# A change to a kernel

A Trainium2 kernel in raw Bass. Each change is traced through the code before it is run; then its result is given, and at the end why.

## The inputs

From the reference program:

~~~python
kernel_name = 'mk_gnn_ffn_d2_gnn_r8_9377a1'
~~~

The reference program's inputs, by name, type and shape:

~~~text
x: float32 [6250, 256]
src: int32 [100000]
dst: int32 [100000]
edge_weight: float32 [100000]
L0_gnn_w_nbr: float32 [256, 256]
L0_gnn_w_own: float32 [256, 256]
L0_gnn_bias: float32 [256]
L0_ffn_Wr: float32 [256, 8]
L0_ffn_br: float32 [8]
L0_ffn_ln_g: float32 [8, 256]
L0_ffn_ln_b: float32 [8, 256]
L0_ffn_W1: float32 [8, 256, 1024]
L0_ffn_b1: float32 [8, 1024]
L0_ffn_W2: float32 [8, 1024, 256]
L0_ffn_b2: float32 [8, 256]
L1_gnn_W: float32 [3, 256, 256]
L1_gnn_b: float32 [3, 256]
L1_gnn_gamma: float32 [3, 256]
L1_gnn_beta: float32 [3, 256]
L1_ffn_W_fx: float32 [256, 512]
L1_ffn_b_fx: float32 [512]
L1_ffn_W_x: float32 [256, 512]
L1_ffn_b_x: float32 [512]
L1_ffn_W_slice: float32 [64, 64]
L1_ffn_b_slice: float32 [64]
L1_ffn_W_q: float32 [64, 64]
L1_ffn_W_k: float32 [64, 64]
L1_ffn_W_v: float32 [64, 64]
L1_ffn_W_out: float32 [512, 256]
L1_ffn_b_out: float32 [256]
L1_ffn_temperature: float32 [1, 8, 1, 1]
~~~

## The kernel

This version passes the check below. Parts that the changes do not touch are left out, as marked.

~~~python
from contextlib import ExitStack
import concourse.bass as bass
from concourse import mybir
P = 128
F32 = mybir.dt.float32
I32 = mybir.dt.int32
U32 = mybir.dt.uint32
ALU = mybir.AluOpType
ACT = mybir.ActivationFunctionType
AX = mybir.AxisListType
EPS = 1e-5
N = 6250
D = 256
KD = D // P
NT = -(-N // P)
LAST = N - (NT - 1) * P
TG = 7
NG = NT // TG
E = 100000
ET = -(-E // P)
EC = -(-ET // P)
EF = -(-E // P)
EB = 17
U = 32
NB = -(-(ET + NT - 1) // U)
STEPS = NB * U
HALF = STEPS // 2
R = 32
OH = 4
AHEAD = OH - 1
Q = 4
LOADS = 8
AW = D + 1
FAR = 1 << 27
NE = 8
HID = 1024
HJ = HID // P
# ... lines 38 to 41 left out
LAYERS = 3
# ... lines 43 to 49 left out
PAIRS = HEADS // 2
PRM = KD + KD + HJ
G = 4
EG = -(-ET // G)
HOTS, LEAD = 8, 6
F = 17
# ... lines 56 to 62 stand in the diff
PC = 7
PT = NT // PC
PIECES = F * PT
AB = 8
CELLS = F * P * NT * P
ORDER = (0, 1, 3, 4, 5, 2, 6)
MM = F * NT
# ... lines 70 to 76 stand in the diff
    return min(MM, AHEAD_MM + -(-(s - TD + 1) * (MM - AHEAD_MM) // (DENSE_END - TD)))
# ... lines 78 to 84 stand in the diff
        s = bucket_done(t + n - 1) + 3
        while min(abs(s - x) for x in taken) < 12:
            s += 1
        out.append((t, n, s))
    return sorted(out, key=lambda a: a[2]) + [(NT - 2, 2, ET + 2)]
GROUPS = batches()
FIRST = [sum(n for _, n, _ in GROUPS[:k]) for k in range(len(GROUPS) + 1)]
def group_of(t):
    return next(k for k, (a, n, _) in enumerate(GROUPS) if a <= t < a + n)
def landed(k, tiles, ring, x):
    return sum(1 for i in range(min(tiles, k // Q * Q + Q)) if i % ring // Q == x)
def build(nc, ins, out, dram):
    with ExitStack() as top:
        def sb(name, shape, dt=F32, ctx=top):
            return ctx.enter_context(nc.sbuf_tensor(name, shape, dt))
        def pb(name, ctx, shape=(P, 512), dt=F32):
            return ctx.enter_context(nc.psum_tensor(name, list(shape), dt))
        def sem(name):
            return top.enter_context(nc.semaphore(name))
        c = dict(ident=sb("ident", [P, P]), eps=sb("eps", [P, 1]), valid=sb("valid", [P, NT]), ACC=sb("ACC", [P, NT + 1, AW]),
                 mvx=sb("mvx", [P, NT, 2]), rsx=sb("rsx", [P, NT]))
        with ExitStack() as g:
            c.update(
                lane=sb("lane", [P, P], F32, g), X=sb("X", [P, NT, D], F32, g),
                ones_row=sb("ones_row", [P, NT], F32, g),
# ... lines 110 to 116 stand in the diff
            c.update(s_clear=sem("a_clear"), s_x2=sem("a_x2"), s_hd=sem("a_hd"))
            moe = dict(
                wt=sb("moe_w", [P, 2, NT], F32, g), pos=sb("moe_pos", [P, 2, NT], I32, g), inv=sb("moe_inv", [P, 2 * (NBLK + 1)], I32, g),
                put=sb("moe_put", [P, 2 * NBLK], I32, g),
                expert=sb("moe_expert", [P, NBLK + 1], I32, g), top=sb("moe_top", [P, NT, 2], F32, g),
# ... lines 122 to 133 left out
def prologue(nc, ins, dram, c, sb, pb, sem):
    with ExitStack() as ctx:
# ... lines 136 to 143 left out
        src_t = sb("src_t", [P, EC, P], I32, ctx)
        dst_t = sb("dst_t", [P, EC, P], I32, ctx)
        w_t = sb("w_t", [P, EC, P], F32, ctx)
        src_f = sb("src_f", [P, EC, P], F32, ctx)
# ... lines 148 to 153 stand in the diff
        deg_i = sb("deg_i", [P, 2, TD], I32, ctx)
        same = sb("same", [P, TD], F32, ctx)
# ... lines 156 to 162 stand in the diff
        firsts = sb("firsts", [P, P], F32, ctx)
        ones = sb("ones_a", [P, P], F32, ctx)
        bad = sb("bad", [P, 7], F32, ctx)
# ... lines 166 to 169 left out
        pH, pB = pb("pH_a", ctx), pb("pB_a", ctx)
        s_const, s_clear, s_tiles, s_flat, s_w = sem("n_const"), sem("n_clear"), sem("n_tiles"), sem("n_flat"), sem("n_w")
        s_x = [sem(f"n_x{k}") for k in range(3)]
        s_cast, s_turn, s_kept, s_took, s_head, s_chain = (sem("n_cast"), sem("n_turn"), sem("n_kept"), sem("n_took"),
# ... lines 174 to 179 left out
        rows = (E - full) // P
        rest = E - full - rows * P
# ... lines 182 to 184 left out
        def _(sp):
            def tiles(a, t):
                sp.dma_start(t[:, 0:EC - 1, :], a[0:full].rearrange("(c p e) -> p c e", p=P, e=P)).then_inc(s_tiles, 16)
                sp.dma_start(t[0:rows, EC - 1, :], a[full:full + rows * P].rearrange("(p e) -> p e", e=P)).then_inc(s_tiles, 16)
                sp.dma_start(t[rows:rows + 1, EC - 1, 0:rest], a[full + rows * P:E].rearrange("(p e) -> p e", p=1)).then_inc(s_tiles, 16)
            def flat(t, first):
                last = E - first - (P - 1) * EF
                sp.dma_start(t[0:P - 1, :], ins["dst"][first:first + (P - 1) * EF].rearrange("(p n) -> p n", n=EF)).then_inc(s_flat, 16)
                sp.dma_start(t[P - 1:P, 0:last], ins["dst"][E - last:E].rearrange("(p n) -> p n", p=1)).then_inc(s_flat, 16)
# ... lines 194 to 204 left out
            for k in range(2):
                sp.dma_start(dram["y"][k * NT * P + N:(k + 1) * NT * P, :], zero[0:NT * P - N, 0:D]).then_inc(s_tab, 16)
# ... lines 207 to 214 left out
        def _(g):
            nc.gpsimd.iota(c["lane"][:, :], [[1, P]], base=0, channel_multiplier=0,
                           allow_small_or_imprecise_dtypes=True).then_inc(s_const, 1)
            nc.gpsimd.iota(part[:, :], [[0, 1]], base=0, channel_multiplier=1,
                           allow_small_or_imprecise_dtypes=True).then_inc(s_const, 1)
            nc.gpsimd.iota(need[:, 0:NL], [[TPB * P, NL]], base=TPB * P, channel_multiplier=0,
                           allow_small_or_imprecise_dtypes=True).then_inc(s_const, 1)
            nc.gpsimd.iota(need[:, NL:NL + NH], [[TPB * P, NH]], base=(F + TPB) * P, channel_multiplier=0,
                           allow_small_or_imprecise_dtypes=True).then_inc(s_const, 1)
            nc.gpsimd.memset(c["ident"][:, :], 0.0).then_inc(s_const, 1)
            g.wait_ge(s_const, 5)
            nc.gpsimd.affine_select(out=c["ident"][:, :], in_=c["ident"][:, :], compare_op=ALU.not_equal,
                                    fill=1.0, base=0, pattern=[[-1, P]], channel_multiplier=1).then_inc(s_const, 1)
# ... lines 228 to 233 stand in the diff
            act.wait_ge(s_clear, 1)
            for g in range(NG - 1):
                act.dma_start(c["X"][:, g * TG:(g + 1) * TG, :],
                              x[g * TG * P:(g + 1) * TG * P, :].rearrange("(t p) d -> p t d", p=P)).then_inc(s_x[X_OF[g]], 16)
            act.dma_start(c["X"][:, (NG - 1) * TG:NT - 1, :],
                          x[(NG - 1) * TG * P:(NT - 1) * P, :].rearrange("(t p) d -> p t d", p=P)).then_inc(s_x[2], 16)
            act.dma_start(c["X"][0:LAST, NT - 1, :], x[(NT - 1) * P:N, :]).then_inc(s_x[2], 16)
# ... lines 241 to 247 left out
            act.activation(dcol[:, HALF_T:EC * P], pN[1][:, 0:EC * P - HALF_T], ACT.Copy).then_inc(s_kept, 1)
            act.wait_ge(s_turn, 3)
            act.activation(c["step_w"][:, 0:HALF_T], pO[0][:, :], ACT.Copy)
            act.activation(c["step_w"][:, HALF_T:ET], pO[1][:, 0:ET - HALF_T], ACT.Copy).then_inc(s_kept, 1)
# ... lines 252 to 266 left out
        def _(pe):
            pe.wait_ge(s_const, 6)
# ... lines 269 to 273 left out
            def turn(t):
# ... lines 275 to 277 left out
                if t >= 2:
                    pe.wait_ge(s_xt, t - 1)
                for k in range(KD):
# ... lines 281 to 287 stand in the diff
                if t + 1 < NT:
                    turn(t + 1)
                pe.wait_ge(s_xt, t + 1)
# ... lines 291 to 295 left out
                for n, bank in enumerate((pN[t % 2], pO[t % 2])):
# ... lines 297 to 300 left out
                if t == 2 * TG:
                    pe.wait_ge(s_chain, DOUBTS)
                    pe.matmul(pB[:, 0:1], ones[:, :], bads[:, :], start=True, stop=True).then_inc(s_head, 1)
        @block.vector
        def _(v):
            n = [0]
            def done(i):
                i.then_inc(s_chain, 1)
                n[0] += 1
            def then(i):
                done(i)
                v.wait_ge(s_chain, n[0])
# ... lines 313 to 323 left out
            def normalised(t):
                if t >= 2 * TG:
                    v.wait_ge(s_T, t - 2 * TG + 1)
                v.tensor_scalar(xn[:, t % (2 * TG), :], c["X"][:, t, :], c["mv"][:, t, 0:1], c["rs"][:, t:t + 1],
                                ALU.subtract, ALU.mult).then_inc(s_xn, 1)
            def own(t):
                v.wait_ge(s_M, t + 1)
                v.tensor_tensor(c["ACC"][:, t, 0:D], pO[t % 2][:, 0:D], c["X"][:, t, :], ALU.add).then_inc(s_own, 1)
                v.wait_ge(s_own, t + 1)
                v.tensor_tensor(c["ACC"][:, t, 0:D], c["ACC"][:, t, 0:D], bias[:, :], ALU.add)
# ... lines 334 to 350 stand in the diff
                    v.tensor_scalar(c["step_off"][:, 0:EG], head_f[:, 0, :], float(NT - 1), float(AW), ALU.min, ALU.mult)
                    v.tensor_scalar(c["mask"][:, 0, :], head_f[:, 1, :], part[:, 0:1], None, ALU.is_le)
                    v.tensor_scalar(c["mask"][:, 1, :], head_f[:, 1, :], part[:, 0:1], None, ALU.is_gt)
                elif t == 4:
                    v.wait_ge(s_flat, 96)
                    then(v.tensor_tensor(falls[:, :], now_i[:, :], next_i[:, :], ALU.is_gt))
                    v.tensor_reduce(bad[:, 0:1], falls[:, :], AX.X, ALU.add)
# ... lines 358 to 374 stand in the diff
            v.memset(dst_t[:, EC - 1, :], NT * P - 1)
            v.memset(src_t[:, EC - 1, :], 0)
            v.memset(w_t[:, EC - 1, :], 0.0)
            v.memset(now_i[96:P, :], NT * P)
            v.memset(next_i[96:P, :], NT * P)
            v.memset(c["X"][:, NT - 1, :], 0.0)
# ... lines 381 to 384 left out
            v.memset(firsts[:, :], 0.0).then_inc(s_clear, 1)
# ... lines 386 to 390 left out
            v.tensor_copy(dst_f[:, :, :], dst_t[:, :, :]).then_inc(s_cast, 1)
            v.tensor_copy(src_f[:, :, :], src_t[:, :, :]).then_inc(s_cast, 1)
# ... lines 393 to 395 left out
            v.tensor_copy(c["step_src"][:, HALF_T:ET], pT[1][:, 0:ET - HALF_T]).then_inc(s_took, 1)
# ... lines 397 to 413 left out
def sort_edges(nc, ins, dram, t, rows, own):
    BK = NT + 1
    G = EF // EB
    src_i, w_f, rec, bkt_i, bkt, mask, run, one, pos_f = (t[k] for k in (
        "src_i", "w_f", "rec", "bkt_i", "bkt", "mask", "run", "one", "pos_f"))
    pos_i, number, cnt, tot, off, before, now, stage, pW, pC, dst_i, ones = (t[k] for k in (
        "pos_i", "number", "cnt", "tot", "off", "before", "now", "stage", "pW", "pC", "dst_i", "ones"))
    s_c, s_dma, s_v, s_b, s_d = own("z_c"), own("z_dma"), own("z_v"), own("z_b"), own("z_d")
    s_cnt, s_mm, s_now, s_put = own("z_cnt"), own("z_mm"), own("z_now"), own("z_put")
    RECORDS = 9
    with nc.Block() as block:
# ... lines 425 to 437 left out
        def _(g):
# ... lines 439 to 441 left out
            nc.gpsimd.affine_select(out=before[:, :], in_=ones[:, :], compare_op=ALU.is_gt, fill=0.0,
                                    base=0, pattern=[[1, P]], channel_multiplier=-1).then_inc(s_c, 1)
# ... lines 444 to 464 left out
            def then(i):
                i.then_inc(s_v, 1)
                n[0] += 1
                v.wait_ge(s_v, n[0])
# ... lines 469 to 508 left out
    with nc.Block() as block:
        @block.sync
        def _(sp):
# ... lines 512 to 514 left out
            rest = E - (P - 1) * EF
# ... lines 516 to 528 left out
def general_lists(nc, ins, dram, c, sb, pb):
    held = []
    def own(name):
# ... lines 532 to 534 left out
    rest = E - full * EF
# ... lines 536 to 538 left out
    with ExitStack() as ctx:
        BK = NT + 1
        t = dict(
# ... lines 542 to 547 left out
            mask=sb("mask_o", [P, EF], F32, ctx),
# ... lines 549 to 566 left out
def step_lists(nc, dram, c, sb, pb, own):
    full = (EC - 1) * P * P
    rows = (E - full) // P
    rest = E - full - rows * P
    with ExitStack() as ctx:
# ... lines 572 to 574 left out
        src_f = sb("src_f_p", [P, EC, P], F32, ctx)
        dst_f = sb("dst_f_p", [P, EC, P], F32, ctx)
# ... lines 577 to 588 left out
        s_const = own("p_const")
# ... lines 590 to 595 left out
        s_mm = own("p_mm")
# ... lines 597 to 601 left out
        def heads(a, t, shift):
# ... lines 603 to 665 left out
                v.tensor_tensor(c["step_dst"][:, r], tmp2[:, r], ps[2 + h][:, 0:HALF], ALU.add)
# ... lines 667 to 679 left out
def settle(eng, at=None):
    if not isinstance(at, int):
        eng.nop(nofuse=True)
def ring_tiles(r, name, sb, ctx):
    r.update(rows=sb(f"rows_{name}", [P, R, AW], F32, ctx), now=sb(f"now_{name}", [P, R], I32, ctx),
             hot=sb(f"hot_{name}", [P, OH, P], F32, ctx))
# ... lines 686 to 702 left out
def steps_tensor(nc, c, r, pe, psum, width, layer, bodies=(0, NB), between=None):
    scaled = isinstance(layer, int) and layer == 0
    with pe.Fori(*bodies) as i:
        landed = [pe.snap((layer * NB + i) * (16 * Q * U // R) + 16 * Q * (n + 1)) for n in range(U // R)]
# ... lines 707 to 723 left out
    def hot(s, slot):
        v.tensor_scalar(r["hot"][:, slot, :], c["lane"][:, :], c["step_dst"][:, bass.ds(s, 1)], None,
                        ALU.is_equal).then_inc(r["s_hot"], 1)
# ... lines 727 to 746 left out
            v.tensor_tensor(a, psum[u % OH][:, 0:width], a, ALU.add).then_inc(r["s_add"], 1)
# ... lines 748 to 753 left out
        landed = [act.snap((layer * NB + i) * (16 * Q * U // R) + 16 * Q * (n + 1)) for n in range(U // R)]
# ... lines 755 to 794 left out
    offs = None
    def hot(k):
        v.tensor_scalar(r["hots"][:, k % HOTS, :], c["lane"][:, :], c["step_dst"][:, k:k + 1], None,
                        ALU.is_equal).then_inc(r["s_hot"], 1)
# ... lines 799 to 814 left out
def bucket_offsets(nc, c, g, n):
    _, offs = nc.values_load_multi_w_load_instructions(
        c["step_off"][0:1, g:g + n], engines=(mybir.EngineType.DVE,), min_val=0, max_val=AW * (NT - 1),
        skip_runtime_bounds_check_because="prologue() keeps every group's bucket within 0 and NT - 1")
    return offs
def add_group(c, v, bank, g, off, width):
    acc = c["ACC"][:, :, :].rearrange("p t d -> p (t d)")
    for k, lanes in enumerate((acc[:, 0:NT * AW], acc[:, AW:(NT + 1) * AW])):
        a = lanes[:, bass.ds(off, width)]
        v.scalar_tensor_tensor(out=a, in0=bank[:, 0:width], scalar=c["mask"][:, k, g:g + 1], in1=a,
                               op0=ALU.mult, op1=ALU.add).then_inc(c["ring"]["s_add"], 1)
# ... lines 826 to 862 left out
    rows = dram["tokens"].rearrange("(t p) d -> p t d", p=P)
# ... lines 864 to 869 left out
        at = 0
# ... lines 871 to 993 left out
                    v.tensor_scalar(c["X"][:, t + k, :] if half else u1[:, k, :], source(t, k, half), mv[:, k, 0:1],
                                    rs[:, k:k + 1], ALU.subtract, ALU.mult).then_inc(q["x" if half else "u"], 1)
# ... lines 996 to 1013 left out
            def kept(i):
                t, n, _ = batch(i)
                v.wait_ge(q["top"], t * 2 + 2 * n)
                settle(v)
                v.tensor_copy(moe["top"][:, bass.ds(t, n), :], t8[:, 0:n, 0:2])
                v.tensor_copy(moe["idx"][:, bass.ds(t, n), :], i8[:, 0:n, 0:2])
# ... lines 1020 to 1139 left out
def place(nc, c, moe, sb, pb, sem):
    with ExitStack() as ctx:
# ... lines 1142 to 1144 left out
        before = sb("before", [P, P], F32, ctx)
# ... lines 1146 to 1159 left out
        base = sb("base", [P, NE], F32, ctx)
# ... lines 1161 to 1163 left out
        s_c, s_v, s_e, s_r, s_mm = sem("l_const"), sem("l_step"), sem("l_exp"), sem("l_gap"), sem("l_mm")
# ... lines 1165 to 1167 left out
        def _(g):
# ... lines 1169 to 1174 left out
            nc.gpsimd.affine_select(out=before[:, :], in_=ones[:, :], compare_op=ALU.is_gt, fill=0.0,
                                    base=0, pattern=[[1, P]], channel_multiplier=-1).then_inc(s_c, 1)
# ... lines 1177 to 1190 left out
            def then(ins):
                ins.then_inc(s_v, 1)
                n[0] += 1
                v.wait_ge(s_v, n[0])
# ... lines 1195 to 1246 left out
def invert(nc, c, moe, sb, pb, sem):
    COLS = SLOTS // P
    M = 2 * TG
    with ExitStack() as ctx:
        lane_i = sb("lane_i", [P, 2, NT], I32, ctx)
# ... lines 1252 to 1259 left out
        rows = sb("rows_i", [P, M, P], F32, ctx)
        cols = sb("cols_i", [P, M, COLS], F32, ctx)
        s_c, s_v, s_hot, s_mm = sem("i_const"), sem("i_v"), sem("i_hot"), sem("i_mm")
# ... lines 1263 to 1284 left out
                    v.tensor_scalar(rows[:, n, :], c["lane"][:, :], lane_f[:, k, bass.ds(t, 1)], None, ALU.is_equal)
                    v.tensor_scalar(cols[:, n, :], c["lane"][:, 0:COLS], col_f[:, k, bass.ds(t, 1)], token[:, k, bass.ds(t, 1)],
                                    ALU.is_equal, ALU.mult).then_inc(s_hot, 1)
# ... lines 1288 to 1304 left out
        def _(pe):
            def body(g):
                for n in range(M):
                    pe.wait_ge(s_hot, g * M + (n + 1))
                    first = isinstance(g, int) and g == 0 and n == 0
                    last = isinstance(g, int) and g == NG - 1 and n == M - 1
# ... lines 1311 to 1316 left out
def experts(nc, ins, dram, c, moe, sb, pb, sem):
    with ExitStack() as ctx:
# ... lines 1319 to 1333 left out
        pH = [pb(f"pH_e{k}", ctx) for k in range(HJ // 2)]
# ... lines 1335 to 1344 left out
        def pairs(eng, body):
# ... lines 1346 to 1438 left out
        def _(g):
# ... lines 1440 to 1474 left out
            for x in range(CHAINS):
                g.wait_ge(s_acc[x], 16 * (TD // CHAINS))
PLACED = 8
def dense_places(v, c, d, s_ed, s_ix):
# ... lines 1479 to 1486 left out
    v.tensor_scalar(d["aside"][:, :], d["aside"][:, :], float(CELLS), None, ALU.add).then_inc(s_ix, 1)
# ... lines 1488 to 1498 left out
    v.tensor_scalar(parts[:, 0, :], parts[:, 0, :], float(CELLS), None, ALU.min).then_inc(s_ix, 1)
    v.wait_ge(s_ix, 6)
    v.tensor_tensor(d["aside"][:, :], d["aside"][:, :], parts[:, 0, :], ALU.subtract).then_inc(s_ix, 1)
# ... lines 1502 to 1508 left out
def convolutions(nc, ins, dram, c, moe, sb, pb, sem):
    with ExitStack() as ctx:
        w = sb("w_g", [P, LAYERS, KD, D], F32, ctx)
        vec = sb("vec_g", [P, 3, LAYERS, D], F32, ctx)
        b = dict(
# ... lines 1514 to 1517 left out
            "w", "z", "stat", "mv", "sd", "rs", "zz", "z2", "z3", "xin", "T", "xt", "M", "h", "tab")}
        bank = [pb(f"bank_g{k}", ctx) for k in range(8)]
        b.update(pS=bank[0:OH], pT=bank[4:6], pM=bank[6:8])
# ... lines 1521 to 1527 stand in the diff
            with ExitStack() as own:
                b.update(z=sb("z_p", [P, TG, D], F32, own), xin=sb("xin_p", [P, TG, D], F32, own),
                         xt=sb("xt_p", [P, TG, D], F32, own))
                ring_tiles(c["ring"], "p", sb, own)
                layers_apart(nc, dram, c, b, q)
        with nc.Else():
# ... lines 1534 to 1540 stand in the diff
    for u in range(TG):
        v.bn_stats(b["stat"][:, u, :], src(u)).then_inc(q["stat"], 1)
    v.wait_ge(q["stat"], n * TG + TG)
# ... lines 1544 to 1596 left out
def combine(nc, ins, dram, c, moe, b, q, sb, sem):
    w, vec, xin, mv, rs = b["w"], b["vec"], b["xin"], b["mv"], b["rs"]
    with ExitStack() as ctx:
        got = sb("got_c", [P, 2, 2, TG, D], F32, ctx)
        s_sum = sem("c_sum")
# ... lines 1602 to 1604 left out
        def _(sp):
# ... lines 1606 to 1611 left out
            for k, name in enumerate(("L1_gnn_b", "L1_gnn_gamma", "L1_gnn_beta")):
                sp.dma_start(vec[:, k, :, :], ins[name].rearrange("(o l) d -> o l d", o=1).to_broadcast([P, LAYERS, D])).then_inc(q["w"], 16)
# ... lines 1614 to 1616 left out
            for g in range(NG):
                if g + 2 < NG:
                    sp.wait_ge(s_sum, (g + 1) * 2 * TG)
                    load(g + 2)
                tiles = slice(g * TG, (g + 1) * TG)
                sp.wait_ge(s_sum, (g + 1) * 2 * TG)
                sp.dma_start(x2[:, tiles, :], c["X"][:, tiles, :]).then_inc(c["s_x2"], 16)
                sp.wait_ge(q["h"], g * TG + TG)
                sp.dma_start(table[:, tiles, :], c["ACC"][:, tiles, 0:D]).then_inc(q["tab"], 16)
                sp.wait_ge(c["s_x2"], 16 * (g + 1))
                sp.dma_start(c["X"][:, tiles, :], c["ACC"][:, tiles, 0:D]).then_inc(c["s_hd"], 16)
# ... lines 1628 to 1639 left out
        def _(v):
            for g in range(NG):
# ... lines 1642 to 1647 left out
                        v.scalar_tensor_tensor(out=c["X"][:, t, :], in0=got[:, g % 2, k, u, :], scalar=moe["wt"][:, k, t:t + 1],
                                               in1=c["X"][:, t, :] if k else c["ACC"][:, t, 0:D],
                                               op0=ALU.mult, op1=ALU.add).then_inc(s_sum, 1)
                v.wait_ge(s_sum, g * (2 * TG) + 2 * TG)
                moments(v, b, q, g, lambda u: c["X"][:, g * TG + u, :])
                for u in range(TG):
                    v.wait_ge(q["M"], g * TG + 1)
                    v.tensor_scalar(xin[:, u, :], c["X"][:, g * TG + u, :], mv[:, u, 0:1], rs[:, u:u + 1],
                                    ALU.subtract, ALU.mult).then_inc(q["xin"], 1)
# ... lines 1657 to 1674 left out
def layers_apart(nc, dram, c, b, q):
    z, vec, mv, rs = b["z"], b["vec"], b["mv"], b["rs"]
    r = c["ring"]
    with nc.Block() as block:
        @block.sync
        def _(sp):
            sp.dma_start(c["X"][:, :, :], dram["x2"].rearrange("(t p) d -> p t d", p=P)).then_inc(c["s_x2"], 16)
            with sp.Fori(1, LAYERS) as l:
                nodes_sync(sp, dram, c, q, l)
            sp.wait_ge(q["tab"], 16 * NG * LAYERS)
# ... lines 1685 to 1693 left out
                steps_tensor(nc, c, r, pe, b["pS"], D, l)
                nodes_tensor(pe, c, b, q, l)
            steps_tensor(nc, c, r, pe, b["pS"], D, LAYERS)
        @block.scalar
        def _(act):
            with act.Fori(1, LAYERS) as l:
                nodes_scalar(act, c, b, q, l)
            with act.Fori(0, NG) as g:
                act.wait_ge(q["mv"], LAYERS * NT + g * TG + TG)
                act.activation(b["sd"][:, :], mv[:, :, 1], ACT.Sqrt, bias=c["eps"][:, 0:1]).then_inc(q["sd"], 1)
        @block.vector
        def _(v):
            def row(k, l):
                return vec[:, k, bass.ds(l, 1), :].rearrange("p o d -> p (o d)")
            def epilogue(l, g):
# ... lines 1709 to 1715 left out
                for u in range(TG):
                    v.scalar_tensor_tensor(out=z[:, u, :], in0=z[:, u, :], scalar=mv[:, u, 0:1], in1=row(1, l),
                                           op0=ALU.subtract, op1=ALU.mult).then_inc(q["z2"], 1)
# ... lines 1719 to 1722 left out
            with v.Fori(1, LAYERS) as l:
                steps_vector(nc, c, r, v, b["pS"], D, l)
                v.wait_ge(r["s_add"], (l + 1) * STEPS + OH)
# ... lines 1726 to 1730 left out
            v.wait_ge(r["s_add"], (LAYERS + 1) * STEPS + OH)
            v.wait_ge(c["s_x2"], 16 * NG + 16)
            with v.Fori(0, NG) as g:
                epilogue(LAYERS - 1, g)
                v.wait_ge(q["z3"], (LAYERS - 1) * NT + g * TG + TG)
                for u in range(TG):
                    t = g * TG + u
                    v.scalar_tensor_tensor(out=c["ACC"][:, t, 0:D], in0=z[:, u, :], scalar=0.0, in1=c["X"][:, t, :],
                                           op0=ALU.max, op1=ALU.add).then_inc(q["zz"], 1)
                result_moments(v, c, b, q, g * TG, TG)
# ... lines 1741 to 1747 stand in the diff
    BEFORE = [landed(ET, ET, R, x) for x in range(RG // Q)]
    EACH = [landed(GT, GT, RG, x) for x in range(RG // Q)]
    TAB = 16 * NG
# ... lines 1751 to 1756 stand in the diff
        @block.sync
        def _(sp):
            def piece(n):
                i, k = n % PIECES // PT, ORDER[n % PT]
                if n >= AB:
                    sp.wait_ge(d["s_used"], n - AB + 1)
                sp.dma_start(d["piece"][:, n % AB, :, :], dense_piece(dram, i, k)).then_inc(d["s_piece"][n % AB // 2], 16)
            def store(l, k):
                t, n, _ = GROUPS[k]
# ... lines 1766 to 1769 left out
            def refill(l, a, e):
                table = tables[l].rearrange("(t p) d -> p t d", p=P)
                sp.wait_ge(q["tab"], TAB + 16 * (TILES * (l - 1) + 1 + max(group_of(t) for t in range(a, e))))
                sp.dma_start(c["X"][:, a:e, :], table[:, a:e, :]).then_inc(c["s_hd"], 16)
# ... lines 1774 to 1779 left out
            loaded = 0
            for l in range(1, LAYERS + 1):
                for s in range(TD, ET):
# ... lines 1783 to 1785 left out
                    for k, (t, n, at) in enumerate(GROUPS):
                        if l < LAYERS and s == at + 21:
                            store(l, k)
                        if l == LAYERS and s == at - 12:
                            if k == 0:
                                sp.wait_ge(q["M"], LAYERS * NT + 1)
                            residual(k)
                    if l < LAYERS and s == DENSE_END + 1:
                        sp.wait_ge(d["s_used"], l * PIECES)
                        for g in ORDER[0:5]:
                            refill(l, g * PC, g * PC + PC)
                    if l < LAYERS and s == ET - 14:
                        refill(l, ORDER[5] * PC, ORDER[5] * PC + PC)
                if l < LAYERS:
                    for k, (t, n, at) in enumerate(GROUPS):
                        if at + 21 >= ET:
                            store(l, k)
                            if k == TILES - 2:
# ... lines 1804 to 1806 left out
            sp.wait_ge(q["tab"], TAB + 16 * TILES * (LAYERS - 1))
        @block.gpsimd
        def _(g):
            for l in range(1, LAYERS + 1):
                g.wait_ge(q["tab"], TAB + 16 * TILES * (l - 1))
                for i in range(GT):
                    n, s, x = ET + (l - 1) * GT + i, TD + i, i % RG
                    if i % Q == 0 and i >= RG:
                        g.wait_ge(r["s_mm"], n - RG + Q)
                    nc.gpsimd.indirect_dma_start(
                        out=d["rows"][:, x, :], out_offset=None, in_=tables[l - 1][:, :],
                        in_offset=bass.IndirectOffsetOnAxis(ap=c["step_src"][:, s:s + 1], axis=0)).then_inc(r["s_row"][x // Q], 16)
        @block.tensor
        def _(pe):
            def turns(l, k):
                _, n, _ = GROUPS[k]
# ... lines 1823 to 1839 left out
            def dense(l, first, last):
                for m in range(first, last):
# ... lines 1842 to 1848 left out
                    if x == 0 and o >= 2:
                        pe.wait_ge(d["s_sum"], o - 1)
                    if m % PC == 0 and (n % 2 == 0 or m == 0):
                        pe.wait_ge(d["s_piece"][n % AB // 2], 32 * (n // AB) + (32 if n // 2 * 2 + 1 < LAYERS * PIECES else 16))
                    mm = pe.matmul(pD[o % 2][:, 0:D], d["piece"][:, n % AB, x % PC, :], c["X"][:, ORDER[x // PC] * PC + x % PC, :],
# ... lines 1854 to 1871 stand in the diff
                            if s == at + 14:
# ... lines 1873 to 1878 stand in the diff
                            turns(l, k)
                        if at + 18 >= ET:
                            products(l, k)
        @block.scalar
        def _(act):
            for l in range(1, LAYERS + 1):
                for k, (t, n, _) in enumerate(GROUPS):
# ... lines 1886 to 1898 left out
                        act.activation(c["ACC"][:, t + u, 0:D], pM[u], ACT.Copy, scale=dinv(t + u)).then_inc(q["h"], 1)
        @block.vector
        def _(v):
# ... lines 1902 to 1909 stand in the diff
                v.tensor_tensor(c["ACC"][:, i, 0:D], pD[o % 2][:, 0:D], c["ACC"][:, i, 0:D], ALU.add).then_inc(d["s_sum"], 1)
            def sums(l, k):
                t, n, _ = GROUPS[k]
                if t < F:
                    v.wait_ge(d["s_sum"], (l - 1) * F + t + n)
                if l < LAYERS:
                    v.wait_ge(q["xin"], l * NT + FIRST[k])
                for u in range(n):
                    v.scalar_tensor_tensor(out=z[:, u, :], in0=c["ACC"][:, t + u, 0:D], scalar=dinv(t + u),
                                           in1=row(0, l), op0=ALU.mult, op1=ALU.add).then_inc(q["z"], 1)
            def stats(l, k):
                _, n, _ = GROUPS[k]
# ... lines 1922 to 1933 left out
            def gains(l, k):
                _, n, _ = GROUPS[k]
                for u in range(n):
                    v.scalar_tensor_tensor(out=z[:, u, :], in0=z[:, u, :], scalar=mv[:, u, 0:1], in1=row(1, l),
                                           op0=ALU.subtract, op1=ALU.mult).then_inc(q["z2"], 1)
# ... lines 1939 to 1962 left out
            def nodes(l, k, u):
# ... lines 1964 to 1971 left out
                elif u == 6:
                    gains(l, k)
                elif u == 7:
                    shifts(l, k)
                elif u == 9 and l == LAYERS:
                    results(l, k)
                elif u == 10 and l == LAYERS:
                    result_stats(l, k)
# ... lines 1980 to 2007 stand in the diff
                        nodes(l, k, u)
def slices(nc, ins, out, c, sb, pb, sem):
    with ExitStack() as ctx:
# ... lines 2011 to 2020 left out
def fold_weights(nc, ins, c, wc, bc, diag, sb, pb, sem):
    with ExitStack() as ctx:
# ... lines 2023 to 2033 left out
        s_zero, s_in, s_xt, s_T, s_mm, s_v = (sem("f_zero"), sem("f_in"), sem("f_xt"), sem("f_T"), sem("f_mm"), sem("f_v"))
# ... lines 2035 to 2048 left out
        def _(g):
            nc.gpsimd.affine_select(out=c["X"][:, NT - 1, :], in_=c["X"][:, NT - 1, :], compare_op=ALU.is_ge,
                                    fill=0.0, base=LAST - 1, pattern=[[0, D]], channel_multiplier=-1)
            nc.gpsimd.affine_select(out=c["mvx"][:, NT - 1, :], in_=c["mvx"][:, NT - 1, :], compare_op=ALU.is_ge,
                                    fill=0.0, base=LAST - 1, pattern=[[0, 2]], channel_multiplier=-1).then_inc(s_mask, 1)
        @block.vector
        def _(v):
# ... lines 2056 to 2069 left out
            v.wait_ge(s_mm, KD + 1)
# ... lines 2071 to 2100 left out
def slice_nodes(nc, c, wc, bc, SWT, sums, sb, pb, sem):
    SW = HEADS * GS
    UN, RS = 8, 4
    LEAD = 5
    BODY = 8
    with ExitStack() as ctx:
# ... lines 2107 to 2115 left out
        s_sum, s_inv, s_sw, s_W, s_swt, s_S, s_zero, s_end = (sem("s_sum"), sem("s_inv"), sem("s_sw"), sem("s_W"),
# ... lines 2117 to 2120 left out
        pS = [pb(f"pS_s{k}", ctx) for k in range(PAIRS)]
        block = ctx.enter_context(nc.Block())
        def heads(ap):
# ... lines 2124 to 2140 left out
                v.tensor_scalar(un[:, x, 0:D], c["X"][:, t, :], c["mvx"][:, bass.ds(t, 1), 0], c["rsx"][:, bass.ds(t, 1)],
                                ALU.subtract, ALU.mult).then_inc(s_un, 1)
# ... lines 2143 to 2223 left out
def attend(nc, ins, c, diag, sums, mo, sb, pb, sem):
    with ExitStack() as ctx:
# ... lines 2226 to 2237 left out
        at = sb("at_t", [P, PAIRS, P], F32, ctx)
        atT = sb("atT_t", [P, PAIRS, P], F32, ctx)
        oT = sb("oT_t", [P, PAIRS, P], F32, ctx)
        bank = [pb(f"bank_t{k}", ctx) for k in range(8)]
# ... lines 2242 to 2252 left out
        def _(pe):
            def done(n, fn):
                pe.wait_ge(s_v, n)
                for a in range(PAIRS):
                    mm = fn(a)
                mm.then_inc(s_pe, 1)
# ... lines 2259 to 2284 left out
        def _(v):
            s_c = sem("t_chain")
            n = [0]
            def then(i):
                i.then_inc(s_c, 1)
                n[0] += 1
                v.wait_ge(s_c, n[0])
# ... lines 2292 to 2323 left out
            def wide(k):
# ... lines 2325 to 2340 left out
def project(nc, ins, out, c, SWT, mo, sb, pb, sem):
    with ExitStack() as ctx:
# ... lines 2343 to 2345 left out
        s_in, s_wt, s_b, s_mm, s_x, s_out = sem("o_in"), sem("o_wt"), sem("o_b"), sem("o_mm"), sem("o_x"), sem("o_out")
# ... lines 2347 to 2388 left out
                    v.tensor_tensor(c["X"][:, t, :], c["X"][:, t, :], bo[:, :], ALU.add).then_inc(s_b, 1)
# ... lines 2390 to 2393 left out
                    v.tensor_tensor(c["X"][:, t, :], pO[u][:, 0:D], c["X"][:, t, :], ALU.add).then_inc(s_x, 1)
# ... lines 2395 to 2413 left out
    for name, shape, dt in (("src", (E,), I32), ("dst", (E,), I32), ("weight", (E,), F32), ("rec", (P * EF, 4), F32), ("A", (CELLS + ED, 1), F32)):
# ... lines 2415 to 2418 left out
~~~

## The check

Each version is built for the chip and then run in the instruction-level simulator with its race detector on. The run must end, and the outputs must be finite and agree with the reference within bounds. A version can fail by a data race, a semaphore race, a deadlock, NaN or inf, wrong values, a read of memory that it has not written, or a refusal by the build. The simulator fills memory that was never written with NaN and refuses most reads of bytes that still belong to an earlier tile.

## Change 1, to the kernel above

~~~diff
--- before.py
+++ after.py
@@ -56,7 +56,10 @@
 TD = 16 * F - 8
 ED = TD * P
 GT = ET - TD
-GG = -(-GT // G)
+GB, GP = 8, 2
+GG = -(-GT // GB)
+LOW = P // 4
+EP = -(-ET // GP)
 RG = 24
 MAXDEG = 64
 CHAINS = 4
@@ -70,7 +73,7 @@
 AHEAD_MM = 40
 DENSE_END = 738
 SLACK = 12
-LANES, DOUBTS = 6, 15
+LANES, DOUBTS = 7, 16
 def quota(s):
     if s >= DENSE_END:
         return MM
@@ -78,7 +81,7 @@
 def bucket_done(i):
     return min(s for s in range(TD, ET) if quota(s) >= NT * (i + 1))
 def batches():
-    out = [(t, 2, 16 * (t + 2) + SLACK) for t in range(F, NT - 2, 2)]
+    out = [(t, 2, 16 * (t + 2) + 2 * GB) for t in range(F, NT - 2, 2)]
     taken = [s for _, _, s in out]
     for t in range(0, F, 2):
         n = min(2, F - t)
@@ -110,7 +113,7 @@
                 step_src=sb("step_src", [P, STEPS + R], I32, g), step_dst=sb("step_dst", [P, STEPS + AHEAD], F32, g),
                 step_w=sb("step_w", [P, STEPS], F32, g), step_off=sb("step_off", [P, STEPS], I32, g),
                 dinv=sb("dinv", [P, NT], F32, g), apart=sb("apart", [P, 1], I32, g),
-                mask=sb("mask", [P, 2, EG], F32, g),
+                mask=sb("mask", [P, 2, EG], F32, g), step_low=sb("step_low", [P, GT], F32, g), target=sb("target", [P, GG], F32, g),
                 mv=sb("mv", [P, NT, 2], F32, g), rs=sb("rs", [P, NT], F32, g),
             )
             c["ring"] = gather_ring(dram["table"], sem)
@@ -148,6 +151,10 @@
         dst_f = sb("dst_f", [P, EC, P], F32, ctx)
         dcol = sb("dcol", [P, EC * P], F32, ctx)
         lane_i = sb("lane_i_a", [P, 2, ET], I32, ctx)
+        low_i = dst_t[:, :, :].rearrange("p c e -> p (c e)")
+        turned_d, turned_s = (t[:, :, :].rearrange("p c e -> p (c e)") for t in (dst_f, src_f))
+        pairs, wide = turned_d[:, 0:EP], turned_s[:, 0:EP - 1]
+        base = turned_d[:, EP:EP + 2 * GG].rearrange("p (k g) -> p k g", k=2)
         now_i = sb("now_i", [P, EF], I32, ctx)
         next_i = sb("next_i", [P, EF], I32, ctx)
         falls = sb("falls", [P, EF], F32, ctx)
@@ -156,7 +163,7 @@
         head = sb("head", [P, EG], F32, ctx)
         head_i = sb("head_i", [P, 3, EG], I32, ctx)
         head_f = sb("head_f", [P, 2, EG], F32, ctx)
-        wide = sb("wide", [P, EG - 1], F32, ctx)
+        base_i = sb("base_i", [P, 2, GG], I32, ctx)
         NL, NH = NB - LAG, (NT - 2 - F) // 2
         need = sb("need", [P, NL + NH], F32, ctx)
         part = sb("part", [P, 1], F32, ctx)
@@ -228,6 +235,8 @@
             g.wait_ge(s_chain, LANES)
             nc.gpsimd.affine_select(out=c["step_dst"][:, ET - 1:ET], in_=c["step_dst"][:, ET - 1:ET], compare_op=ALU.is_ge,
                                     fill=-1.0, base=rest - 1, pattern=[[0, 1]], channel_multiplier=-1).then_inc(s_const, 1)
+            nc.gpsimd.affine_select(out=c["step_low"][:, GT - 1:GT], in_=c["step_low"][:, GT - 1:GT], compare_op=ALU.is_ge,
+                                    fill=-1.0, base=rest - 1, pattern=[[0, 1]], channel_multiplier=-1).then_inc(s_const, 1)
         @block.scalar
         def _(act):
             x = ins["x"]
@@ -281,7 +290,7 @@
                     mm = pe.transpose(pT[t % 2][:, k * P:(k + 1) * P], xn[:, t % (2 * TG), k * P:(k + 1) * P], c["ident"][:, :])
                 mm.then_inc(s_T, 1)
             pe.wait_ge(s_kept, 1)
-            pe.matmul(pH[:, 0:EG], firsts[:, :], dcol[:, 0:EG * G:G], start=True, stop=True).then_inc(s_head, 1)
+            pe.matmul(pH[:, 0:EP], firsts[:, :], dcol[:, 0:EP * GP:GP], start=True, stop=True).then_inc(s_head, 1)
             turn(0)
             pe.wait_ge(s_w, 48)
             for t in range(NT):
@@ -334,17 +343,24 @@
             def strand(t):
                 if t == 0:
                     then(v.tensor_copy(lane_i[:, 0, :], dcol[:, 0:ET]))
-                    then(v.tensor_scalar(lane_i[:, 1, :], lane_i[:, 0, :], P - 1, None, ALU.bitwise_and))
+                    v.tensor_scalar(lane_i[:, 1, :], lane_i[:, 0, :], P - 1, None, ALU.bitwise_and)
+                    then(v.tensor_scalar(low_i[:, TD:ET], lane_i[:, 0, TD:ET], LOW - 1, None, ALU.bitwise_and))
                 elif t == 1:
+                    done(v.tensor_copy(c["step_low"][:, :], low_i[:, TD:ET]))
+                    v.memset(base[:, :, :], 0.0)
                     done(v.tensor_copy(c["step_dst"][:, 0:ET], lane_i[:, 1, :]))
                     assert n[0] == LANES
                 elif t == 2:
                     v.wait_ge(s_head, 1)
-                    v.tensor_copy(head_i[:, 0, :], pH[:, 0:EG])
-                    then(v.tensor_copy(head[:, :], pH[:, 0:EG]))
+                    v.tensor_copy(head_i[:, 0, :], pH[:, 0:EP:G // GP])
+                    v.tensor_copy(pairs, pH[:, 0:EP])
+                    for k in range(4):
+                        heads = pH[k * LOW:(k + 1) * LOW, TD // GP + k:EP:4]
+                        v.tensor_copy(base[k * LOW:(k + 1) * LOW, 0, 0:heads.shape[1]], heads)
+                    then(v.tensor_copy(head[:, :], pH[:, 0:EP:G // GP]))
                     v.tensor_scalar(head_i[:, 1, :], head_i[:, 0, :], 7, None, ALU.arith_shift_right)
                     v.tensor_scalar(head_i[:, 2, :], head_i[:, 0, :], P - 1, None, ALU.bitwise_and)
-                    then(v.tensor_tensor(wide[:, :], head[:, 1:EG], head[:, 0:EG - 1], ALU.subtract))
+                    then(v.tensor_tensor(wide, pairs[:, 1:EP], pairs[:, 0:EP - 1], ALU.subtract))
                 elif t == 3:
                     v.tensor_copy(head_f[:, 0, :], head_i[:, 1, :])
                     then(v.tensor_copy(head_f[:, 1, :], head_i[:, 2, :]))
@@ -358,17 +374,24 @@
                 elif t == 5:
                     then(v.tensor_tensor(same[:, :], deg_i[:, 0, :], deg_i[:, 1, :], ALU.is_equal))
                     v.tensor_reduce(bad[:, 1:2], same[:, :], AX.X, ALU.add)
-                    v.tensor_scalar(wide[:, :], wide[:, :], float(P), None, ALU.is_ge)
+                    v.tensor_scalar(wide, wide, float(LOW), None, ALU.is_ge)
                     then(v.tensor_tensor(need[:, 0:NL], head[:, 10:8 * NL + 3:8], need[:, 0:NL], ALU.is_lt))
                     then(v.tensor_tensor(need[:, NL:NL + NH], head[:, 4 * F + 10:4 * F + 8 * NH + 3:8], need[:, NL:NL + NH], ALU.is_lt))
                 elif t == 6:
-                    v.tensor_reduce(bad[:, 2:3], wide[:, :], AX.X, ALU.add)
+                    v.tensor_reduce(bad[:, 2:3], wide, AX.X, ALU.add)
                     v.tensor_reduce(bad[:, 3:4], need[:, :], AX.X, ALU.add)
                     v.tensor_scalar(bad[:, 4:5], head[:, TD // G:TD // G + 1], float((F - 1) * P), None, ALU.is_lt)
                     v.tensor_scalar(bad[:, 5:6], head[:, TD // G:TD // G + 1], float(F * P), None, ALU.is_ge)
-                    then(v.tensor_scalar(bad[:, 6:7], head[:, EG - 1:EG], float(N - P), None, ALU.is_lt))
+                    then(v.tensor_scalar(bad[:, 6:7], head[:, EG - 1:EG], float(N - LOW), None, ALU.is_lt))
                     done(v.tensor_reduce(bads[:, :], bad[:, :], AX.X, ALU.add))
                     assert n[0] == DOUBTS
+                elif t == 7:
+                    then(v.tensor_scalar(base_i[:, 0, :], base[:, 0, :], -1.0, part[:, 0:1], ALU.mult, ALU.add))
+                    then(v.tensor_scalar(base_i[:, 1, :], base_i[:, 0, :], LOW - 1, None, ALU.bitwise_and))
+                    then(v.tensor_copy(base[:, 1, :], base_i[:, 1, :]))
+                    then(v.tensor_tensor(base_i[:, 0, :], base[:, 0, :], base[:, 1, :], ALU.add))
+                    then(v.tensor_scalar(base_i[:, 1, :], base_i[:, 0, :], P - 1, None, ALU.bitwise_and))
+                    v.tensor_copy(c["target"][:, :], base_i[:, 1, :])
                 elif t == 2 * TG + 4:
                     v.wait_ge(s_head, 2)
                     v.tensor_scalar(c["apart"][:, :], pB[:, 0:1], 1.0, None, ALU.min)
@@ -1521,7 +1544,7 @@
         with ExitStack() as own:
             b.update(xin=sb("xin_g", [P, TG, D], F32, own), xt=sb("xt_g", [P, TG, D], F32, own))
             combine(nc, ins, dram, c, moe, b, q, sb, sem)
-        d = dict(s_piece=[sem(f"h_piece{k}") for k in range(AB // 2)], s_used=sem("h_used"), s_sum=sem("h_sum"))
+        d = dict(s_piece=[sem(f"h_piece{k}") for k in range(AB // 2)], s_used=sem("h_used"), s_sum=sem("h_sum"), s_mid=sem("h_mid"), s_spread=sem("h_spread"))
         apart = nc.values_load(c["apart"][0:1, 0:1], min_val=0, max_val=1,
                                skip_runtime_bounds_check_because="it is the minimum of 1 and a count")
         with nc.If(apart > 0):
@@ -1534,7 +1557,8 @@
             with ExitStack() as own:
                 b.update(z=sb("z_h", [P, 2, D], F32, own), xin=sb("xin_h", [P, 2, D], F32, own),
                          xt=sb("xt_h", [P, 2, D], F32, own))
-                d.update(rows=sb("rows_h", [P, RG, D], F32, own), hot=sb("hot_h", [P, HOTS, P], F32, own),
+                d.update(rows=sb("rows_h", [P, RG, D], F32, own), hot=sb("hot_h", [P, 2 * GB, LOW], F32, own), mid=sb("mid_h", [P, 2, D], F32, own),
+                         spread=sb("spread_h", [P, 2, P], F32, own),
                          piece=sb("piece_h", [P, AB, PC, P], F32, own), bank=bank)
                 layers_hybrid(nc, dram, c, b, d, q)
 def moments(v, b, q, n, src):
@@ -1741,7 +1765,7 @@
 def layers_hybrid(nc, dram, c, b, d, q):
     z, vec, xin, xt, stat, mv, sd, rs = (b[k] for k in ("z", "vec", "xin", "xt", "stat", "mv", "sd", "rs"))
     bank = d["bank"]
-    pS, pD = bank[0:OH], bank[6:8]
+    pA, pR, pD = bank[0:2], bank[2:4], bank[6:8]
     pT, pM = ([bank[k][:, 0:D], bank[k][:, D:2 * D]] for k in (4, 5))
     r = c["ring"]
     tables = [dram["table"], dram["table1"], dram["table2"]]
@@ -1751,6 +1775,10 @@
     TILES = len(GROUPS)
     def dinv(t):
         return c["dinv"][:, t:t + 1]
+    def tiles_of(h):
+        return range(h * GB, min(h * GB + GB, GT))
+    def rows_of(h):
+        return -(-len(tiles_of(h)) // GP) * LOW
     def used(l, s):
         return (l - 1) * PIECES + quota(s) // PC
     with nc.Block() as block:
@@ -1854,18 +1882,34 @@
                                    start=(x == 0), stop=(x == NT - 1))
                     if m % PC == PC - 1:
                         mm.then_inc(d["s_used"], 1)
+            def lanes(l, h):
+                n, tiles = ET + (l - 1) * GT, tiles_of(h)
+                m = (l - 1) * GG + h
+                for x in sorted({i % RG // Q for i in tiles}):
+                    last = max(i for i in tiles if i % RG // Q == x)
+                    pe.wait_ge(r["s_row"][x], 16 * (BEFORE[x] + (l - 1) * EACH[x] + landed(last, GT, RG, x)))
+                pe.wait_ge(r["s_hot"], n + tiles[-1] + 1)
+                if m >= 2:
+                    pe.wait_ge(d["s_mid"], m - 1)
+                for i in (*tiles[0::GP], *tiles[1::GP]):
+                    k = i % GB // GP * LOW
+                    pe.matmul(pA[h % 2][k:k + LOW, 0:D], d["hot"][:, i % (2 * GB), :], d["rows"][:, i % RG, :],
+                              start=(i % GP == 0), stop=(i % GP == GP - 1), tile_position=(0, k)).then_inc(r["s_mm"], 1)
+            def spread(l, h):
+                m, k = (l - 1) * GG + h, rows_of(h)
+                pe.wait_ge(d["s_mid"], m + 1)
+                if m >= 2:
+                    pe.wait_ge(r["s_add"], 2 * (EG + m - 1))
+                pe.matmul(pR[h % 2][:, 0:D], d["spread"][0:k, h % 2, :], d["mid"][0:k, h % 2, :],
+                          start=True, stop=True).then_inc(d["s_spread"], 1)
             for l in range(1, LAYERS + 1):
                 dense(l, 0, AHEAD_MM)
                 for i in range(GT):
-                    n, s, x = ET + (l - 1) * GT + i, TD + i, i % RG
-                    if i % Q == 0:
-                        pe.wait_ge(r["s_row"][x // Q], 16 * (BEFORE[x // Q] + (l - 1) * EACH[x // Q] + landed(i, GT, RG, x // Q)))
-                    if i % 2 == 0:
-                        pe.wait_ge(r["s_hot"], n + 2)
-                    if i % G == 0:
-                        pe.wait_ge(r["s_add"], 2 * (EG + (l - 1) * GG + max(i // G - OH + 1, 0)))
-                    pe.matmul(pS[i // G % OH][:, 0:D], d["hot"][:, i % HOTS, :], d["rows"][:, x, :],
-                              start=(i % G == 0), stop=(i % G == G - 1 or i == GT - 1)).then_inc(r["s_mm"], 1)
+                    s = TD + i
+                    if i % GB == 0:
+                        lanes(l, i // GB)
+                        if i >= GB:
+                            spread(l, i // GB - 1)
                     dense(l, AHEAD_MM if i == 0 else quota(s - 1), quota(s))
                     if l < LAYERS:
                         for k, (_, _, at) in enumerate(GROUPS):
@@ -1873,6 +1917,7 @@
                                 turns(l, k)
                             if s == at + 18:
                                 products(l, k)
+                spread(l, GG - 1)
                 if l < LAYERS:
                     for k, (_, _, at) in enumerate(GROUPS):
                         if at + 14 >= ET:
@@ -1902,8 +1947,22 @@
             def row(k, l):
                 return vec[:, k, l - 1, :]
             def hot(i):
-                v.tensor_scalar(d["hot"][:, i % HOTS, :], c["lane"][:, :], c["step_dst"][:, TD + i:TD + i + 1], None,
+                v.tensor_scalar(d["hot"][:, i % (2 * GB), :], c["lane"][:, 0:LOW], c["step_low"][:, i:i + 1], None,
                                 ALU.is_equal).then_inc(r["s_hot"], 1)
+            def kept(l, h):
+                k = rows_of(h)
+                v.wait_ge(r["s_mm"], ET + (l - 1) * GT + tiles_of(h)[-1] + 1)
+                v.tensor_scalar(d["spread"][:, h % 2, :], c["lane"][:, :], c["target"][:, h:h + 1], None, ALU.is_equal)
+                v.tensor_copy(d["mid"][0:k, h % 2, :], pA[h % 2][0:k, 0:D]).then_inc(d["s_mid"], 1)
+            offs = {}
+            def added(l, h):
+                m, g = (l - 1) * GG + h, TD // G + GB // G * h
+                if h % 4 == 0:
+                    loaded = bucket_offsets(nc, c, g, min(LOADS, EG - g))
+                    offs.update({h + k: loaded[GB // G * k] for k in range(4) if GB // G * k < len(loaded)})
+                v.wait_ge(d["s_spread"], m + 1)
+                v.wait_ge(r["s_add"], 2 * (EG + m))
+                add_group(c, v, pR[h % 2], g, offs[h], D)
             def dense_sum(l, i):
                 o = (l - 1) * F + i
                 v.wait_ge(d["s_used"], PT * (o + 1))
@@ -1980,28 +2039,26 @@
                 elif u == 11 and l == LAYERS:
                     result_moments(l, k)
             for l in range(1, LAYERS + 1):
-                first, groups = ET + (l - 1) * GT, EG + (l - 1) * GG
-                offs = None
-                for i in range(LEAD):
+                for i in range(GB):
                     hot(i)
                 for i in range(GT + 2):
-                    s = TD + i
-                    if i >= 2:
-                        v.wait_ge(r["s_mm"], first + i - 1)
-                    if i + LEAD < GT:
-                        hot(i + LEAD)
-                    if i >= 2 and ((i - 2) % G == G - 1 or i - 2 == GT - 1):
-                        g = (i - 2) // G
-                        if g % LOADS == 0:
-                            offs = bucket_offsets(nc, c, TD // G + g, min(LOADS, GG - g))
-                        v.wait_ge(r["s_add"], 2 * (groups + g))
-                        add_group(c, v, pS[g % OH], TD // G + g, offs[g % LOADS], D)
+                    s, h = TD + i, i // GB
+                    if i % GB == 0 and h >= 1:
+                        kept(l, h - 1)
+                        if h >= 2:
+                            added(l, h - 2)
+                    if i + GB < GT:
+                        hot(i + GB)
                     for x in range(F):
                         if s == bucket_done(x) + 3:
-                            v.wait_ge(r["s_add"], 2 * (groups + (max(i, 1) - 1) // G))
+                            v.wait_ge(r["s_add"], 2 * (EG + (l - 1) * GG + max(h - 1, 0)))
                             dense_sum(l, x)
                     for k, (_, _, at) in enumerate(GROUPS):
                         nodes(l, k, s - at)
+                for h in range((GT + 1) // GB, GG):
+                    kept(l, h)
+                for h in range((GT + 1) // GB - 1, GG):
+                    added(l, h)
                 v.wait_ge(r["s_add"], 2 * (EG + l * GG))
                 for k, (_, _, at) in enumerate(GROUPS):
                     for u in range(max(ET + 2 - at, 0), 12):
~~~

### Trace

1. The diff in order.
- Constants: GB=8, GP=2, GG=ceil(518/8)=65 (ET=782, TD=264, GT=518), LOW=32, EP=391. LANES becomes 7 and DOUBTS 16.
- batches(): the slack becomes 16 steps.
- Persistent `step_low` [P,518] and `target` [P,65].
- Prologue aliases: `low_i` on dst_t, `pairs` and `base` on dst_f, `wide` on src_f; new `base_i`.
- A second affine_select, on `step_low`; pH gets 391 columns.
- strand 0, 1, 2, 5, 6 edited; strand 7 new.
- Semaphores s_mid and s_spread; tiles `hot` [P,16,32], `mid`, `spread`; banks pA 0-1, pR 2-3.
- PE: `lanes` and `spread` replace the per-tile matmul. DVE: `kept` and `added` replace the per-group add.

2. Counts in the prologue. strand 0 and 1 now count 2+2 where they counted 2+1, so 6 becomes 7. strands 2 to 6 keep their nine, so 15 becomes 16. strand 7 counts only after DOUBTS, and PE's wait is a ge. GpSimd's wait on 7 covers the `step_low` copy, which increments before the `step_dst` copy. The last tile has rest=100000-98304-13*128=32 valid lanes, the same for both selects. The counts agree.

3. Do the aliases destroy live data? `low_i` overwrites dst_t after its cast on the same engine. `base` and `pairs` overwrite dst_f, yet strand 0 reads `dcol`, which is the kept transpose of those values. `wide` overwrites src_f after DVE has already copied the `step_src` transposes. base ends at column 391+130=521 of 896. The memset of base in strand 1 and the copies of strand 2 overlap on one engine; the loop lines between the strands are left out. Nothing printed shows a loss.

4. The arithmetic of `target`. pH column j holds the first dst of pair j. For quadrant k, columns 132+k, 136+k, ... give 65 heads for k=0..2 and 64 for k=3. strand 7 computes base + ((p - base) & 31), the one value in [base, base+31] congruent to p mod 32, then & 127. `wide` rejects any pair whose next head is 32 or more away, and head[195] (tile 780) covers the last pair with N-32. Each dependent step uses `then`. The unset cell at k=3, h=64 is not used: rows_of(64)=ceil(6/2)*32=96. The values are right.

5. PSUM accumulation in `lanes`. Outputs go to partitions 0, 32, 64 and 96 with tile_position (0,k), matching the output's start partition. `start` comes on the even tile and `stop` on the odd one. The Trainium skill's PSUM page says that the written-bits are cleared per bank and 32-partition quadrant, so the four open groups in one bank do not disturb each other. Two tiles accumulate per quadrant, with no loss.

6. `hot` slots. hot(i+8) writes slot (i+8)%16, last used by tile i-8. At i=8, kept(0) first waits s_mm >= ET+8, all of group 0. At i=504, kept(62) covers the group before. Across layers the tail runs kept(64), since (519)//8=64, and added(63), added(64). hot counts 8+510=518 per layer. This holds.

7. pA, pR, mid and spread with GG odd. Layer 2's h=0 has m=65 and reuses pA[0] right after h=64. lanes waits only s_mid >= 64, but PE has already passed `spread(l, GG - 1)`, which waits s_mid >= 65. For pR[0], spread(2,0) waits adds through m=63 only; before it, though, lanes waits on s_hot of layer 2, and DVE issues those after `v.wait_ge(r["s_add"], 2 * (EG + l * GG))`. kept(h) overwrites spread[h%2] after lanes(h), which PE issued after spread(h-2), and matmuls complete in program order per the Trainium skill's TensorE page. These reuses are ordered.

8. Can it deadlock? lanes(h) needs hots that DVE issues after kept(h-2). spread(h-1) needs kept(h-1), which needs only lanes(h-1). added(h-2) at i=8h needs spread(h-2), which PE issues before lanes(h). dense_sum needs a quota three steps back. No cycle shows in the printed lines.

9. `added` offsets: at h=0, g=66, eight are loaded and every second is kept, for h=0..3. At h=64, g=194 and two are loaded. mask column 66+2h is the head of tile TD+8h. Four pairs of under 32 span less than 128, so two adjacent buckets suffice.

10. Now the ring of gathered rows, whose producer the diff leaves alone. GpSimd: `if i % Q == 0 and i >= RG: g.wait_ge(r["s_mm"], n - RG + Q)`, then a DMA into `d["rows"][:, x, :]` with x=i%24. This wait treats s_mm as a count in tile order: the first i-20 matmuls are taken to be tiles 0..i-21. Does the new PE order keep that?

11. `for i in (*tiles[0::GP], *tiles[1::GP])` with tiles 0..7 issues 0, 2, 4, 6, 1, 3, 5, 7, each with `.then_inc(r["s_mm"], 1)`. Take layer 1, i=24: n=ET+24, wait s_mm >= ET+4. The fourth increment of group 0 comes from tile 6. Tiles 0, 2, 4, 6 are then done; tiles 1 and 3 are not. GpSimd proceeds to gather tiles 24 to 27 into slots 0 to 3. Slots 1 and 3 are still to be read by the matmuls of tiles 1 and 3.

12. Does anything else order them? The gather's other wait is q["tab"], once per layer. The PE's s_row wait precedes the matmuls and only orders old data before the read. At i=28 the wait is ET+8, which covers the whole group, so that quad is safe. At i=32 the wait is ET+12: group 1 has finished tiles 8, 10, 12, 14, and slots 9 and 11 are exposed. A middle trip, i=256: needed tiles 232..235, wait ET+236, and of group 29 (232..239) only 232, 234, 236, 238 are finished, so 233 and 235 are unread. It repeats for every full group whose slots are refilled, in all three layers. The DMA write and the PE read of the same bytes have no order.

13. Would values show it? A gather has about 1 µs to first byte on the SWDGE path, and tiles 1 and 3 are the next two matmuls, so the bytes may well be read in time. That is timing, not order; a race detector sees an unordered write after a read.

14. One place remains: `sums` reads ACC at s=at, where i is a multiple of 8 for t >= F. added(h-2) is issued in the same trip, with only hot(i+8) between. The printed `sums` has no s_add wait for t >= F; the lines of `nodes` before u == 6 are left out, so this stays open. The same engine also needs a wait for a read after a write, so it could be a second race.

15. Space grows by about 2.3 KiB persistently and 1 KiB in the hybrid phase; the total cannot be formed.

16. Weighing: steps 11 and 12 give an unordered overwrite of `d["rows"]` from the printed lines alone, met in the first layer at i=24, whatever the schedule. Values are likely still right on most schedules, and the race report should come first. The open point of step 14 has the same class. The forecast is a data race.

Verdict before the run: it fails with a data race (chance of passing: 8 in 100).

### Result

The version failed with a data race.

~~~text
RaceCondition: Single-core race (core 0)
WRITE(rows_h) without proper synchronization with prior op READ(rows_h) which is PE instruction #3657, but this WRITE is only synchronized with PE instructions through #3656. The current op is SDMA packets on SWDGE queue 0 (qPoolDynamic) engines 0,1,2,3,4,5,6,7,8,9,10,11,12,13,14,15 (#1297 on engine 0).
Prior Instruction I-27674 :  PE Matmult out=[dt.float32@bank_g0_set:[[512, 32], [1, 256]]] in=[dt.float32@rows_h_set+256:[[6144, 128], [1, 256]], dt.float32@hot_h_set+32:[[512, 128], [1, 32]]] start_tensor_calc=False stop_tensor_calc=True tile_size=(128, 32) tile_position=(0, 0)  update:S[s_mm]++1
Current Instruction I-22663 :  PL DMACopy out=[dt.float32@rows_h_set+256:[[6144, 128], [1, 256]]] in=[dt.float32@table_set:[[256, 6272], [1, 256]], dt.int32@step_src_set+289:[[864, 128], [1, 1]], R[Pool_last_index_22661]] queue=qPoolDynamic mode=Copy oob_is_err=True cce_op=AluOpType.bypass single_packet=False ant_dge_precooked=False  update:S[s_row0]+=16
~~~

## Trying a fix

Steps 11 and 12 found this fault: I-22663 gathers tile 25 (`step_src` column 289) over slot 1, while I-27674, tile 1's matmul, PE #3657, is uncovered. The wait must count the whole group. Step 14's read and `refill`'s place after `store` are mended too.

~~~diff
--- before.py
+++ after.py
@@ -1823,5 +1823,5 @@
                         for g in ORDER[0:5]:
                             refill(l, g * PC, g * PC + PC)
-                    if l < LAYERS and s == ET - 14:
+                    if l < LAYERS and s == ET - 13:
                         refill(l, ORDER[5] * PC, ORDER[5] * PC + PC)
                 if l < LAYERS:
@@ -1841,5 +1841,5 @@
                     n, s, x = ET + (l - 1) * GT + i, TD + i, i % RG
                     if i % Q == 0 and i >= RG:
-                        g.wait_ge(r["s_mm"], n - RG + Q)
+                        g.wait_ge(r["s_mm"], n - RG + (GB if i % GB == 0 else Q))
                     nc.gpsimd.indirect_dma_start(
                         out=d["rows"][:, x, :], out_offset=None, in_=tables[l - 1][:, :],
@@ -1972,4 +1972,6 @@
                 if t < F:
                     v.wait_ge(d["s_sum"], (l - 1) * F + t + n)
+                else:
+                    v.wait_ge(r["s_add"], 2 * (EG + (l - 1) * GG + (GROUPS[k][2] - TD) // GB - 1))
                 if l < LAYERS:
                     v.wait_ge(q["xin"], l * NT + FIRST[k])
~~~

At i=24 the wait becomes ET+8, at i=28 it stays ET+8, so every refilled group is read first. The `sums` wait counts only adds already issued. The batch of tile 16 moves from 744 to 748, so its store at 769 now precedes the `refill` that needs it, formerly at 768, which would likely have hung. No space is added. The left-out lines of `nodes` and `store` remain the risk. Chance of passing: 77 in 100.

The patched version passed the check.

The pass confirms that waiting for the whole reordered group cures the race while PE keeps the change's order. That the wait "must count the whole group" is stricter than needed: in the order 0, 2, 4, 6, 1, 3, 5, 7 the sixth increment already covers tiles 0 to 3, so ET+6 would order the refill at i=24, and the patch waits for two more matmuls. The waits in `sums` and the later `refill` were not tested alone. That the old `refill` "would likely have hung" rests on left-out lines of `store`, a guess. The patched version was not run on a chip.

## Why change 1 failed

A count on a semaphore that ends inside a group names particular instructions of that group only while they increment it in the order that the wait assumes. Before the change PE issued the matmuls in tile order, so GpSimd's count meant that the four old tiles had been read. RG is three whole groups of GB, so a wait for a group's end holds at every refill.

The rule comes from the code and the message; the Trainium skill's overview calls unsynchronised access to the same memory a real hazard. Whether a gather would beat the next matmuls on a chip is not run.

The trace in hindsight. The forecast was right, and steps 10 to 12 decided it: "Slots 1 and 3 are still to be read" is confirmed for slot 1 by the message. Recounted, ET+4 at i=24, ET+12 at i=32 and ET+236 at i=256 all hold.

Step 14 left open a possible second fault, `sums` reading ACC with no s_add wait. In the patched version `sums` waits, for t >= F, for `(GROUPS[k][2] - TD) // GB - 1` groups; for a batch inside the loop these are the groups through h-2, the one added in the same trip. No run shows that the missing wait would have failed; lines of `nodes` are left out.

Step 8 looked for a cycle between PE and DVE and did not follow the shifted batches to the sync engine. With the new `batches()` the batch of tile 16 stands at 748, so its store comes at 769, after the old `refill` at 768. Whether that would have hung was not run.

Step 3 rests partly on left-out lines, and step 13's "may well be read in time" is a guess about timing.

To carry over. When a change reorders instructions that each increment one semaphore, recheck every wait that takes the count as an index: here the ring's refill wait must reach the last increment, in the new order, of the tiles that it overwrites; the end of the reordered group is a simple bound that does.
